# A change to a kernel

A Trainium2 kernel in raw Bass for eight cores. Each change is traced through the code before it is run; then its result is given, and at the end why.

## The inputs

The reference program's inputs, by name, type and shape, before any split over the cores:

~~~text
L0_attn_hidden_states: float32 [4, 2048, 2048]
L0_attn_Wq: float32 [2048, 2048]
L0_attn_bq: float32 [2048]
L0_attn_Wk: float32 [512, 2048]
L0_attn_bk: float32 [512]
L0_attn_Wv: float32 [512, 2048]
L0_attn_bv: float32 [512]
L0_attn_Wo: float32 [2048, 2048]
L0_ffn_down_w: float32 [2048, 1024]
L0_ffn_down_b: float32 [1024]
L0_ffn_up_w: float32 [1024, 2048]
L0_ffn_up_b: float32 [2048]
L0_ffn_router_w: float32 [2048, 8]
L0_ffn_router_b: float32 [8]
L0_ffn_shared_w1: float32 [1024, 1024]
L0_ffn_shared_b1: float32 [1024]
L0_ffn_shared_w2: float32 [1024, 1024]
L0_ffn_shared_b2: float32 [1024]
L0_ffn_core_w: float32 [2048, 2048]
L0_ffn_core_b: float32 [2048]
L0_ffn_e0_w1: float32 [1024, 1024]
L0_ffn_e0_b1: float32 [1024]
L0_ffn_e0_w2: float32 [1024, 1024]
L0_ffn_e0_b2: float32 [1024]
L0_ffn_e1_w1: float32 [1024, 2048]
L0_ffn_e1_b1: float32 [2048]
L0_ffn_e1_w2: float32 [2048, 1024]
L0_ffn_e1_b2: float32 [1024]
L0_ffn_e2_w1: float32 [1024, 3072]
L0_ffn_e2_b1: float32 [3072]
L0_ffn_e2_w2: float32 [3072, 1024]
L0_ffn_e2_b2: float32 [1024]
L0_ffn_e3_w1: float32 [1024, 4096]
L0_ffn_e3_b1: float32 [4096]
L0_ffn_e3_w2: float32 [4096, 1024]
L0_ffn_e3_b2: float32 [1024]
L0_ffn_e4_w1: float32 [1024, 1024]
L0_ffn_e4_b1: float32 [1024]
L0_ffn_e4_w2: float32 [1024, 1024]
L0_ffn_e4_b2: float32 [1024]
L0_ffn_e5_w1: float32 [1024, 2048]
L0_ffn_e5_b1: float32 [2048]
L0_ffn_e5_w2: float32 [2048, 1024]
L0_ffn_e5_b2: float32 [1024]
L0_ffn_e6_w1: float32 [1024, 3072]
L0_ffn_e6_b1: float32 [3072]
L0_ffn_e6_w2: float32 [3072, 1024]
L0_ffn_e6_b2: float32 [1024]
L0_ffn_e7_w1: float32 [1024, 4096]
L0_ffn_e7_b1: float32 [4096]
L0_ffn_e7_w2: float32 [4096, 1024]
L0_ffn_e7_b2: float32 [1024]
~~~

## The kernel

This version passes the check below. Parts that the changes do not touch are left out, as marked.

~~~python
import numpy as np
import ml_dtypes
import concourse.bass as bass
import concourse.mybir as mybir
from concourse.bass_utils import run_bass_kernel_spmd
F32 = mybir.dt.float32
BF16 = mybir.dt.bfloat16
I32 = mybir.dt.int32
AF = mybir.ActivationFunctionType
ALU = mybir.AluOpType
AX = mybir.AxisListType
HID = 2048
T = 1024
L = 1024
NE = 8
HE = [1024, 2048, 3072, 4096, 1024, 2048, 3072, 4096]
NCH = [h // 128 for h in HE]
CH_BASE = np.cumsum([0] + NCH).tolist()
NCH_TOT = sum(NCH)
# ... lines 20 to 26 stand in the diff
EX0 = 17
SW2 = EX0 + 2 * NG
UP0 = SW2 + 1
NBLK = UP0 + 2
# ... lines 31 to 34 left out
class Lane:
# ... lines 36 to 39 left out
    def after(self, *toks):
        for tok in toks:
            if tok is None:
                continue
            c, val = tok
            if self.seen.get(id(c), 0) >= val:
                continue
            self.seen[id(c)] = val
            self.q.append(lambda eng, h=c.h, val=val: eng.wait_ge(h, val))
    def do(self, fn, *toks):
        self.after(*toks)
        self.q.append(fn)
    def step(self, fn, *toks):
        self.after(*toks)
        c = self.count
        c.v += 1
        self.q.append(lambda eng, h=c.h: fn(eng).then_inc(h, 1))
        return (c, c.v)
    def dma(self, c, out, in_, *toks):
        self.after(*toks)
        c.v += 16
        self.q.append(lambda eng, h=c.h: eng.dma_start(out, in_).then_inc(h, 16))
        return (c, c.v)
    def branch(self, count):
# ... lines 64 to 75 stand in the diff
    def run(self, eng):
        for it in self.q:
            it(eng)
def build_nc():
    C = CAP
    nc = bass.Bass("TRN2", target_bir_lowering=False,
                   detect_race_conditions=False)
    def din(name, shape, dt=F32):
        return nc.dram_tensor(name, list(shape), dt, kind="ExternalInput")
    wts = din("wts", (NBLK, 4, 128, 2048))
# ... lines 86 to 88 left out
    bv_b = din("bv_b", (128, 512))
    down_b_t = din("down_b_t", (128, 8))
    up_b_t = din("up_b_t", (128, 16))
    core_b_t = din("core_b_t", (128, 16))
    b1_t = din("b1_t", (128, NCH_TOT + 8))
# ... lines 94 to 105 stand in the diff
        return stx.enter_context(nc.sbuf_tensor(name, list(shape), dt))
    def cnt(name):
        return Count(stx.enter_context(nc.semaphore(name)))
    bank = [stx.enter_context(nc.psum_tensor(f"bk{i}", [128, 512], F32))
            for i in range(8)]
    bankh = [b.bitcast(BF16) for b in bank]
    rA = sb("rA", (128, 16384), F32)
    rB = sb("rB", (128, 8192), F32)
    rC = sb("rC", (128, 8192), F32)
    rD = sb("rD", (128, 4096), F32)
    rE = sb("rE", (128, 4096), F32)
    rS = sb("rS", (128, 4096), F32)
    ms = sb("ms", (128, 6144), F32)
    smx = sb("smx", (128, 528), F32)
    def hv(t):
        return t[:].bitcast(BF16)
    slot = {
# ... lines 123 to 128 left out
    cin = {k: [cnt(f"c{k}_{q}") for q in range(4)] for k in slot}
    bqs = sb("bqs", (128, 16), F32)
    dbs = sb("dbs", (128, 8), F32)
    ubs = sb("ubs", (128, 16), F32)
    cbs = sb("cbs", (128, 16), F32)
# ... lines 134 to 153 stand in the diff
    kvaug = hv(smx)[:, 0:520]
    ksel = hv(smx)[:, 520:776]
    rws = smx[:, 0:512]
    def msl(a, n=512):
        return ms[:, a:a + n]
    cPE, cAC, cDV, cPO = cnt("cPE"), cnt("cAC"), cnt("cDV"), cnt("cPO")
    c_ld = cnt("c_ld")
    c_zf = cnt("c_zf")
# ... lines 162 to 166 left out
    c_ys = [cnt(f"c_ys{i}") for i in range(4)]
    c_ga = [cnt(f"c_ga{i}") for i in range(2)]
    c_rr = cnt("c_rr")
    c_out = cnt("c_out")
    pe, ac, dv, po, sp = Lane(cPE), Lane(cAC), Lane(cDV), Lane(cPO), Lane(None)
    def load(name, blk, *free):
        po.after(*free)
        return [po.dma(cin[name][q], slot[name][:, q * 2048:(q + 1) * 2048],
                       wts.ap()[blk, q]) for q in range(4)]
    bfree = [None] * 8
    def mm(o, lt, r, a, z, skip=False):
        return lambda e: e.matmul(o, lt, r, start=a, stop=z,
                                  skip_group_check=skip)
    def tp(o, i, idn):
        return lambda e: e.transpose(o, i, idn)
    def act(o, i, f, bias=None, scale=None):
        kw = {}
        if bias is not None:
            kw["bias"] = bias
        if scale is not None:
            kw["scale"] = scale
        return lambda e: e.activation(o, i, f, **kw)
    def tt(o, a, b, op):
        return lambda e: e.tensor_tensor(o, a, b, op)
    def ts(o, a, s1, s2, o1, o2=None):
        if o2 is None:
            return lambda e: e.tensor_scalar(o, a, s1, None, o1)
# ... lines 194 to 199 stand in the diff
        return lambda e: e.memset(o, val)
    wk, xb, wv = [], [[], [], [], []], []
    for q in range(4):
        cs = slice(q * 2048, (q + 1) * 2048)
        wk.append(po.dma(cin["D"][q], slot["D"][:, cs], wts.ap()[0, q]))
# ... lines 205 to 211 left out
    bkb, bvb = msl(0), msl(512)
    for s_, d_ in [(bk_b, bkb), (bv_b, bvb), (bq_t, bqs[:]), (down_b_t, dbs[:]),
                   (up_b_t, ubs[:]), (core_b_t, cbs[:]), (b1_t, b1s[:]),
                   (rb_b, rbb[:]), (cst_f, cf[:]), (cst_h, ch[:])]:
# ... lines 216 to 229 stand in the diff
        "p (s g c) -> p s g c", g=4, c=130)[:, :, :, 128:130]
    t_one = dv.step(mset(ones4d, 1.0))
    t1 = [msl(1024), msl(1536)]
    t2 = [msl(2048), msl(2560)]
# ... lines 234 to 238 left out
    def kv_evict(s, kb, vb, tk, tv):
        i = s % 2
        ring_free = t_kv[s - 8] if s >= 8 else None
        dv.after(t_ld)
        a = dv.step(tt(t1[i], bank[kb][:], bkb, ALU.add), tk)
        bfree[kb] = a
# ... lines 245 to 251 left out
        bfree[vb] = v
# ... lines 253 to 284 left out
    t_x2done = tvs[3]
# ... lines 286 to 289 left out
    for n, b in enumerate((3, 0, 1)):
        pe.after(*xb[b])
        for s4 in range(4):
            s = 4 + 4 * n + s4
            kb = 2 * (s % 3)
            toks = []
# ... lines 296 to 303 left out
            kv_evict(s, kb, kb + 1, toks[0], toks[1])
            while kv_next <= s - 3:
                kv_state(kv_next)
                kv_next += 1
# ... lines 308 to 319 stand in the diff
    wq[3] = load("C1", WQ0 + 3)
    wq[1] = load("A2", WQ0 + 1, t_x2done)
    wq[2] = load("A3", WQ0 + 2, t_x3done)
    OS = ["D", "E", "S", "B0"]
# ... lines 324 to 327 left out
    at = lambda th, h: slot[f"C{th}"][:, h * 512:(h + 1) * 512]
    rdn = [ms[0:48, 5120:5376].bitcast(BF16), ms[0:48, 5376:5632].bitcast(BF16)]
    rcp = ms[0:16, 5632:6144]
    bcs = [msl(0), msl(512)]
# ... lines 332 to 342 left out
        bfree[6] = bfree[7] = c
# ... lines 344 to 349 left out
    def den_mm(th, h):
# ... lines 351 to 353 left out
        f = mm(bank[6 + th][0:16, :], ksel[:, h * 16:h * 16 + 16], sq(th, h),
               h == 0, h == 15)
        return pe.step(f)
# ... lines 357 to 363 stand in the diff
    def attn_head(th, h):
        b = pe.step(mm(bank[5][:], sel[:, h * 128:(h + 1) * 128], rdn[th],
                       True, True), t_rd[th], t_sel, bfree[5])
        n = pe.step(mm(bank[4][:], kvaug[:, (h // 4) * 130:(h // 4) * 130 + 128],
# ... lines 368 to 375 stand in the diff
    t1_tok = [None, None]
    q_last = [None] * 4
    nq = 0
    for th in range(2):
        for f_ in range(16):
            bi = nq % 3
            i = nq % 2
            blk = f_ // 4
# ... lines 384 to 429 left out
    y1 = lambda th, oc: rA[:, th * 8192 + oc * 512:th * 8192 + oc * 512 + 512]
    x2b = lambda th, oc: slot[f"B{1 - th}"][:, oc * 512:(oc + 1) * 512]
    gx2 = lambda th, oc: slot[f"C{th}"][:, oc * 512:(oc + 1) * 512]
    xr = [[rA[:, 12288 + i * 512:12288 + (i + 1) * 512] for i in range(4)],
          [msl(1024 + i * 512) for i in range(4)]]
    S1 = [rA[:, 14336:14848], msl(4096)]
    S2 = [rA[:, 14848:15360], msl(4608)]
    sqt = [msl(3072), msl(3584)]
    mean, rstd = msl(0), msl(512)
# ... lines 439 to 441 left out
    t_stat = [None, None]
    t_x2 = [[None] * 16, [None] * 16]
    t_x2b = [[None] * 16, [None] * 16]
    t_gx2 = [[None] * 16, [None] * 16]
# ... lines 446 to 448 left out
    def ln_stats(s1, s2, toks, after_mean):
        a = pe.step(mm(bank[6][:], matf, s1, True, True), bfree[6], *toks)
        b = pe.step(mm(bank[7][:], matf, s2, True, True), bfree[7])
        c = dv.step(cp(mean, bank[6][:]), a, after_mean)
        d = dv.step(tt(rstd, mean, mean, ALU.mult), c)
# ... lines 454 to 460 stand in the diff
                    t_tmp[i])
        b = dv.step(tt(y1(th, oc), tmp[i], rstd, ALU.mult), a)
        t_tmp[i] = b
        t_x2[th][oc] = b
        t_x2b[th][oc] = ac.step(act(x2b(th, oc), y1(th, oc), AF.Copy), b,
                                wo_done[1][3] if th == 1 else t_at[1][15][0])
        t_gx2[th][oc] = ac.step(act(gx2(th, oc), y1(th, oc), AF.Gelu),
                                wo_done[th][3])
    nw = 0
    ys2 = [None, None]
    for th in range(2):
        for oc in range(16):
            bi = nw % 3
            blk = oc // 4
# ... lines 475 to 521 left out
    def router(th):
        pe.after(bfree[5], t_rw)
        for jc in range(16):
            q = jc % 4
            f = mm(bank[5][32 * q:32 * q + 32, :], rws[:, jc * 32:(jc + 1) * 32],
                   y1(th, jc), jc < 4, jc >= 12)
            pe.after(t_x2[th][jc])
# ... lines 529 to 534 stand in the diff
        for k in range(4):
            ti = 4 * th + k
            t_lgm[ti] = pe.step(mm(bank[4][:, ti * 8:(ti + 1) * 8],
# ... lines 538 to 542 left out
    dn_last = [None, None]
    nd = 0
    def down_tile(th, lc):
        nonlocal nd
        bi = nd % 3
        blk = lc // 4
        pe.after(bfree[bi], dn[blk][lc % 4])
        for jc in range(16):
            pe.after(t_x2b[th][jc])
            f = mm(bank[bi][:],
                   slot["DE"[blk]][:, (lc % 4) * 2048 + jc * 128:
                                   (lc % 4) * 2048 + jc * 128 + 128],
                   x2b(th, jc), jc == 0, jc == 15)
            if jc == 15:
                td = pe.step(f)
            else:
                pe.do(f)
        dn_last[blk] = td
        t_gT[th][lc] = ac.step(act(gT(th, lc), bank[bi][:], AF.Gelu,
                                   bias=dbs[:, lc:lc + 1]), td,
                               wo_done[1][2])
        bfree[bi] = t_gT[th][lc]
        nd += 1
        return td
    grow = lambda ti: hv(ms)[:, ti * 1024:(ti + 1) * 1024]
    t_gr = [None] * 8
    def grow_tile(ti):
        th, k = ti // 4, ti % 4
        bi = 6 + ti % 2
        pe.after(bfree[bi])
        for lc in range(8):
            t = pe.step(tp(bankh[bi][:, lc * 128:(lc + 1) * 128],
                           gT(th, lc)[:, k * 128:(k + 1) * 128], idb),
                        t_gT[th][lc])
        t_gr[ti] = dv.step(cp(grow(ti), bankh[bi][:]), t, t_lgm[7],
# ... lines 578 to 599 stand in the diff
        return ms[:, 5120 + i * 64:5184 + i * 64]
    def bc(a):
# ... lines 602 to 607 stand in the diff
    sm = ms[:, 5728:5736]
    p1 = ms[:, 5736:5744]
    t_e = ms[:, 5744:5752]
    sf = ms[:, 5752:5768]
# ... lines 612 to 616 left out
    def d1(fn, *toks):
        nonlocal t_r
        t_r = dv.step(fn, t_r, *toks)
        return t_r
# ... lines 621 to 623 left out
    def routing():
        nonlocal t_r
        d1(tt(lg, bank[4][:, 0:64], rbb[:], ALU.add), t_lgm[7], t_tmp[0], t_tmp[1])
        bfree[4] = t_r
# ... lines 628 to 645 left out
        for t in range(1, 9):
            d1(tt(cMf[:, t * 8:t * 8 + 8], cMf[:, t * 8 - 8:t * 8],
                  Mf[:, t * 8 - 8:t * 8], ALU.add))
        d1(cp(cM, cMf))
        d1(mset(M9, 0.0))
        tm = d1(cp(M9[:, 0:64], Mf))
# ... lines 652 to 664 stand in the diff
        d1(red(sf[:, 8:16], wk_, ALU.add))
        t_sl = d1(cp(slt[:], sf))
        d1(lambda e: e.tensor_reduce(ovm, ov, AX.X, ALU.max))
# ... lines 668 to 674 stand in the diff
        d1(tt(g1, g0, t_e, ALU.mult))
# ... lines 676 to 691 stand in the diff
    nsh = 0
    for hc in range(8):
        for th in range(2):
            bi = nsh % 3
            pe.after(bfree[bi], sw1[hc // 2])
            for lc in range(8):
# ... lines 698 to 702 left out
                if lc == 7:
                    tz = pe.step(f)
                else:
                    pe.do(f)
            t_Us[th][hc] = ac.step(act(Us(th, hc), bank[bi][:], AF.Gelu,
                                       bias=b1s[:, NCH_TOT + hc:NCH_TOT + hc + 1]),
                                   tz, t_d1)
            bfree[bi] = t_Us[th][hc]
            nsh += 1
# ... lines 712 to 717 stand in the diff
            c_sc.v += 16
            def scat(e, ti=ti, k=k):
                return e.indirect_dma_start(
                    xg.ap(), bass.IndirectOffsetOnAxis(
                        ap=slt[:, k * 8 + ti:k * 8 + ti + 1], axis=0),
# ... lines 723 to 867 stand in the diff
                        pe.do(f)
                dst = Yacc[yb][0:m, lh * 512:(lh + 1) * 512]
                if g == 0:
                    t = dv.step(cp(dst, bank[bi][0:m, :]), tm, t_ydma[yb])
                else:
                    t = dv.step(tt(dst, dst, bank[bi][0:m, :], ALU.add), tm,
# ... lines 874 to 910 stand in the diff
    f_y = [cnt(f"f_y{i}") for i in range(4)]
    for ln in (pe, ac, dv, po, sp):
        ln.after(t_fl)
    kept = [ln.branch(c) for ln, c in ((pe, fPE), (ac, fAC), (dv, fDV),
# ... lines 915 to 921 stand in the diff
        lf = list(t_land)
        nzz = 0
        def fload(blk):
            po.after(w_free)
# ... lines 926 to 937 stand in the diff
                    pe.after(fb[bi], tok)
                    for lc in range(8):
                        t = pe.step(tp(bankh[bi][:, lc * 128:lc * 128 + m],
# ... lines 941 to 947 stand in the diff
                    xt.append(fb[bi])
                ya = {}
                for g in range(HE[e] // 1024):
                    gi = GROUPS.index((e, g))
                    ck = fload(EX0 + 2 * gi)
                    us = []
                    for hc in range(8):
                        bi = nzz % 3
                        nzz += 1
                        pe.after(fb[bi], ck[hc // 2], *xt)
# ... lines 958 to 970 stand in the diff
                        us.append(u)
                    xt_free = w_free
                    ck = fload(EX0 + 2 * gi + 1)
                    for lh in range(2):
                        for i, (r, m) in enumerate(tl):
                            bi = 3 + nzz % 3
                            nzz += 1
# ... lines 978 to 984 stand in the diff
                                else:
                                    pe.do(f)
                            dst = Yacc[i][0:m, lh * 512:(lh + 1) * 512]
                            if g == 0:
                                t = dv.step(cp(dst, bank[bi][0:m, :]), w_free, yf[i])
                            else:
                                t = dv.step(tt(dst, dst, bank[bi][0:m, :], ALU.add),
                                            w_free, ya[(i, lh)])
                            fb[bi] = t
# ... lines 994 to 1000 stand in the diff
            ln.after(*yf)
            ln.after(*[t for t in fb if t is not None and t[0] in (fDV, fAC)])
# ... lines 1003 to 1056 stand in the diff
        for k in range(4):
            ti = 4 * th + k
            pe.after(t_acc[ti])
            for lc in range(8):
# ... lines 1061 to 1068 left out
                if k == 3:
# ... lines 1070 to 1072 left out
                    else:
                        bfree[lc] = dv.step(ts(moeT(th, lc), bank[lc][:], 0.1, None,
                                               ALU.mult), t, t_lastmm)
                    t_mo[th][lc] = bfree[lc]
        if th == 0:
# ... lines 1078 to 1115 stand in the diff
                    tu = pe.step(f)
                else:
                    pe.do(f)
            ty = dv.step(stt(y1(th, oc), bank[bi][:], bsum[:, oc:oc + 1],
# ... lines 1120 to 1128 left out
            else:
                s1t = dv.step(tt(S1[th], S1[th], y1(th, oc), ALU.add), ty, s1t)
                s2t = po.step(tt(S2[th], S2[th], sqt[i], ALU.add), tq2, s2t)
                t_sqt[i] = s2t
            nu += 1
# ... lines 1134 to 1146 stand in the diff
        def _(e):
            pe.run(e)
        @blk.scalar
        def _(e):
            ac.run(e)
        @blk.vector
        def _(e):
            dv.run(e)
        @blk.gpsimd
        def _(e):
            po.run(e)
        @blk.sync
        def _(e):
# ... lines 1160 to 1166 left out
def _stage_weights(inp):
# ... lines 1168 to 1188 left out
    col = lambda a: f(a.reshape(-1, 128).T)
# ... lines 1190 to 1195 left out
    m["b1_t"] = f(np.concatenate([col(g(f"e{e}_b1")) for e in range(NE)]
                                 + [col(g("shared_b1"))], axis=1))
    m["b2all"] = f(np.stack([g(f"e{e}_b2") for e in range(NE)] + [g("shared_b2")]))
    rw = np.zeros((128, 16, 32), np.float32)
    rw[:, :, 0:8] = g("router_w").reshape(16, 128, 8).transpose(1, 0, 2)
# ... lines 1201 to 1216 stand in the diff
    h[:, 128:256] = np.triu(np.ones((128, 128)), 1)
    h[:, 256:384] = 1.0
    m["cst_h"] = h.astype(ml_dtypes.bfloat16)
    s = np.zeros((48, 16, 128), np.float32)
# ... lines 1221 to 1246 left out
~~~

## The check

Each version is built for the chip and then run in the instruction-level simulator with its race detector on. The run must end, and the outputs must be finite and agree with the reference within bounds. A version can fail by a data race, a semaphore race, a deadlock, NaN or inf, wrong values, a read of memory that it has not written, or a refusal by the build. The simulator fills memory that was never written with NaN and refuses most reads of bytes that still belong to an earlier tile.

## Change 1, to the kernel above

~~~diff
--- before.py
+++ after.py
@@ -20,7 +20,10 @@
 EPS_ATTN = 1e-6
 EPS_LN = 1e-5
 CAP = [448, 320, 256, 192, 448, 320, 256, 192]
-STRIDE = 1032
+BASE = np.cumsum([0] + CAP).tolist()
+MAIN = BASE[NE]
+OVER = (MAIN + np.cumsum([0] + [1025 - c for c in CAP])).tolist()
+ROWS = OVER[NE]
 GROUPS = [(e, g) for e in range(NE) for g in range(HE[e] // 1024)]
 NG = len(GROUPS)
 WQ0, WO0, DN0, SW1, CO0 = 2, 6, 10, 12, 13
@@ -64,12 +67,12 @@
         kept = (self.q, self.seen, self.count)
         self.q, self.seen, self.count = [], dict(self.seen), count
         return kept
-    def join(self, kept, flag):
+    def join(self, kept, flag, over=True):
         body = self.q
         self.q, self.seen, self.count = kept
         def run_if(eng):
             reg = eng.value_load(flag)
-            with eng.If(reg > 0):
+            with eng.If(reg > 0 if over else reg < 1):
                 for it in body:
                     it(eng)
         self.q.append(run_if)
@@ -94,12 +97,12 @@
     b2all = din("b2all", (9, L))
     rw32 = din("rw32", (128, 512))
     rb_b = din("rb_b", (128, 64))
-    cst_f = din("cst_f", (128, 488))
+    cst_f = din("cst_f", (128, 472))
     cst_h = din("cst_h", (128, 384), BF16)
     sel_h = din("sel_h", (48, 2048), BF16)
     out = nc.dram_tensor("out", [HID, T], F32, kind="ExternalOutput")
-    xg = nc.dram_tensor("xg", [NE * STRIDE, L], BF16, kind="Internal")
-    yd = nc.dram_tensor("yd", [NE * STRIDE, L], F32, kind="Internal")
+    xg = nc.dram_tensor("xg", [ROWS, L], BF16, kind="Internal")
+    yd = nc.dram_tensor("yd", [ROWS, L], F32, kind="Internal")
     import contextlib
     stx = contextlib.ExitStack()
     def sb(name, shape, dt):
@@ -134,20 +137,22 @@
     bsum = sb("bsum", (128, 16), F32)
     b1s = sb("b1s", (128, NCH_TOT + 8), F32)
     rbb = sb("rbb", (128, 64), F32)
-    cf = sb("cf", (128, 488), F32)
+    cf = sb("cf", (128, 472), F32)
     ch = sb("ch", (128, 384), BF16)
     epsc = sb("epsc", (128, 1), F32)
     wc = sb("wc", (128, 256), BF16)
     gat = sb("gat", (128, 16), F32)
     slt = sb("slt", (128, 16), I32)
     flg = sb("flg", (128, 1), I32)
+    zt = sb("zt", (128, 512), BF16)
     matf = cf[:, 0:128]
     selr = cf[:, 128:136]
     w8c = cf[:, 136:200]
     nct = cf[:, 200:264]
     sbase = cf[:, 264:336]
     capc = cf[:, 336:344]
-    wct = cf[:, 344:472]
+    capb = cf[:, 344:408]
+    dlt = cf[:, 408:472]
     idb = ch[:, 0:128]
     trib = ch[:, 128:256]
     oneb = ch[:, 256:384]
@@ -194,6 +199,8 @@
         return lambda e: e.tensor_scalar(o, a, s1, s2, o1, o2)
     def stt(o, a, s, b, o1, o2):
         return lambda e: e.scalar_tensor_tensor(o, a, s, b, o1, o2)
+    def recip(o, i):
+        return lambda e: e.reciprocal(o, i)
     def cp(o, i):
         return lambda e: e.tensor_copy(o, i)
     def mset(o, val):
@@ -216,14 +223,12 @@
         t_ld = sp.dma(c_ld, d_, s_.ap())
     sel = ms[0:48, 4096:5120].bitcast(BF16)
     t_sel = sp.dma(c_sel, sel, sel_h.ap())
-    zy = rC[:, 0:1024]
-    zt = hv(rC)[:, 0:1024]
     dv.do(mset(epsc[:, 0:1], EPS_LN))
-    t_zm = dv.step(mset(zy, 0.0))
-    for e in range(NE):
-        for r0 in range(0, C[e], 128):
-            t_zf = sp.dma(c_zf, xg.ap()[e * STRIDE + r0:e * STRIDE + r0 + 128, :],
-                          zt, t_zm)
+    wc3 = wc[:].rearrange("p (t k) -> p t k", k=32)
+    t_w0 = dv.step(mset(wc[:], 0.0))
+    t_w0 = dv.step(mset(wc3[:, :, 8:16], 10.0), t_w0)
+    t_w0 = dv.step(mset(wc3[:, :, 16:17], 1.0), t_w0)
+    t_zm = dv.step(mset(zt[:], 0.0))
     skr = [hv(rB)[:, i * 512:(i + 1) * 512] for i in range(8)]
     vr = [hv(rB)[:, 4096 + i * 520:4096 + (i + 1) * 520] for i in range(8)]
     ones4d = hv(rB)[:, 4096:4096 + 8 * 520].rearrange(
@@ -308,12 +313,10 @@
             if s == 7:
                 t_x3done = toks[1]
     t_kvw = toks[1]
-    sp.after(t_x2done)
-    for e in range(NE):
-        for r0 in range(C[e], STRIDE, 128):
-            m = min(128, STRIDE - r0)
-            t_zf = sp.dma(c_zf, yd.ap()[e * STRIDE + r0:e * STRIDE + r0 + m, :],
-                          zy[0:m, :])
+    sp.after(t_kvw, t_zm)
+    for r0 in range(0, MAIN, 128):
+        for a in (0, 512):
+            t_zf = sp.dma(c_zf, xg.ap()[r0:r0 + 128, a:a + 512], zt[:])
     QS = ["S", "A2", "A3", "C1"]
     wq = [None] * 4
     wq[0] = load("S", WQ0)
@@ -357,7 +360,7 @@
     def rden(th, tok):
         a = dv.step(ts(rcp, bank[6 + th][0:16, :], EPS_ATTN, None, ALU.add), tok)
         bfree[6 + th] = a
-        b = dv.step(lambda e: e.reciprocal(rcp, rcp), a)
+        b = dv.step(recip(rcp, rcp), a)
         c = dv.step(cp(rdn[th][0:16, :], rcp), b)
         t_rd[th] = dv.step(tt(rdn[th][32:48, :], rcp, rdn[th][0:16, :],
                               ALU.subtract), c)
@@ -368,8 +371,8 @@
                        sq(th, h), True, True), bfree[4])
         c = ac.step(act(bcs[h % 2], bank[5][:], AF.Copy), b, t_bcs[h % 2])
         bfree[5] = c
-        t = dv.step(tt(at(th, h), bank[4][:], bcs[h % 2], ALU.mult), n, c, t_zf,
-                    q_last[3])
+        t = dv.step(tt(at(th, h), bank[4][:], bcs[h % 2], ALU.mult), n, c,
+                    q_last[3] if th else None)
         bfree[4] = t_bcs[h % 2] = t
         return n, t
     t_at = [[None] * 16, [None] * 16]
@@ -454,7 +457,7 @@
         e = dv.step(tt(rstd, bank[7][:], rstd, ALU.subtract), b, d)
         bfree[6], bfree[7] = c, e
         f = ac.step(act(rstd, rstd, AF.Sqrt, bias=epsc[:, 0:1]), e)
-        return dv.step(lambda en: en.reciprocal(rstd, rstd), f), b
+        return dv.step(recip(rstd, rstd), f), b
     def ln1_tile(th, oc):
         i = oc % 2
         a = dv.step(tt(tmp[i], y1(th, oc), mean, ALU.subtract), t_stat[th],
@@ -529,6 +532,7 @@
             tr = pe.step(f)
         t_lg[th] = dv.step(cp(lgt[th], bank[5][:]), tr)
         bfree[5] = t_lg[th]
+        return tr
     def logits(th):
         if th == 0:
             pe.after(bfree[4])
@@ -578,22 +582,22 @@
                            t_tmp[0], t_tmp[1])
         bfree[bi] = t_gr[ti]
     router(0)
-    for lc in range(2):
-        down_tile(0, lc)
+    down_tile(0, 0)
     t_stat[1], _ = ln_stats(S1[1], S2[1], ys2[1], t_tmp[1])
-    for oc in range(16):
-        ln1_tile(1, oc)
+    down_tile(0, 1)
     logits(0)
-    for lc in range(2, 8):
+    down_tile(0, 2)
+    for lc in range(3, 8):
+        for oc in range(3 * lc - 9, 3 * lc - 6):
+            ln1_tile(1, oc)
         t_d0 = down_tile(0, lc)
-    router(1)
+    ln1_tile(1, 15)
+    t_rtd = router(1)
     sw1 = load("B1", SW1, t_d0)
     down_tile(1, 4)
     logits(1)
     for lc in (5, 6, 7):
         down_tile(1, lc)
-    co = [None] * 4
-    co[0] = load("E", CO0, dn_last[1])
     def r3(a):
         return a.rearrange("p (t e) -> p t e", e=8)
     def rt(i):
@@ -602,6 +606,7 @@
         return a.unsqueeze(2).to_broadcast((128, 8, 8))
     lg, e1, mk1, lg2, mk2, wk_, pr, Mf = [rt(i) for i in range(8)]
     sl = ms[:, 5632:5704]
+    ge = ms[:, 5936:6000]
     m1 = ms[:, 5704:5712]
     m2 = ms[:, 5712:5720]
     mx = ms[:, 5720:5728]
@@ -652,13 +657,16 @@
         pe.do(mm(bank[3][:, 0:72], oneb, cM, True, False), tm, bfree[3])
         tr = pe.step(mm(bank[3][:, 0:72], trib, M9, False, True))
         d1(red(sm, pr, ALU.add), x)
-        d1(lambda e: e.reciprocal(sm, sm))
+        d1(recip(sm, sm))
         d1(tt(p1, t_e, sm, ALU.mult), x2)
         d1(tt(p1, p1, sm, ALU.subtract))
         x3 = ac.step(act(t_e, p1, AF.Exp), t_r)
         d1(tt(sl, bank[3][:, 0:72], sbase, ALU.add), tr)
         d1(tt(ov, bank[3][:, 64:72], capc, ALU.subtract))
         bfree[3] = t_r
+        d1(tt(ge, sl[:, 0:64], capb, ALU.is_ge))
+        d1(tt(ge, ge, dlt, ALU.mult))
+        d1(tt(sl[:, 0:64], sl[:, 0:64], ge, ALU.add))
         d1(tt(wk_, mk1, sl[:, 0:64], ALU.mult))
         d1(red(sf[:, 0:8], wk_, ALU.add))
         d1(tt(wk_, mk2, sl[:, 0:64], ALU.mult))
@@ -668,7 +676,7 @@
         d1(ts(ovm, ovm, 0.0, None, ALU.max))
         t_fl = d1(cp(flg[:], ovm))
         d1(ts(sm, t_e, 1.0, None, ALU.add), x3)
-        d1(lambda e: e.reciprocal(sm, sm))
+        d1(recip(sm, sm))
         g0 = gat[:, 0:8]
         g1 = gat[:, 8:16]
         d1(ts(g0, sm, 10.0, None, ALU.mult))
@@ -676,16 +684,13 @@
         d1(tt(r3(e1), r3(mk1), bc(g0), ALU.mult))
         d1(tt(r3(wk_), r3(mk2), bc(g1), ALU.mult))
         d1(tt(e1, e1, wk_, ALU.add))
-        wc3 = wc[:].rearrange("p (t k) -> p t k", k=32)
-        d1(cp(wc3[:, :, 8:24], wct.rearrange("p (t k) -> p t k", k=16)))
-        t_wc = d1(ts(wc3[:, :, 0:8], r3(e1), -1.0, 10.0, ALU.mult, ALU.add))
+        t_wc = d1(ts(wc3[:, :, 0:8], r3(e1), -1.0, 10.0, ALU.mult, ALU.add), t_w0)
         return t_sl, t_fl, t_wc
     for ti in range(4):
         grow_tile(ti)
     t_sl, t_fl, t_wc = routing()
     for lc in range(4):
         t_d1 = down_tile(1, lc)
-    co[1] = load("D", CO0 + 1, dn_last[0])
     Us = lambda th, hc: slot["B0"][:, th * 4096 + hc * 512:
                                    th * 4096 + (hc + 1) * 512]
     t_Us = [[None] * 8, [None] * 8]
@@ -712,6 +717,18 @@
         if hc in (1, 3, 5, 7):
             grow_tile(4 + hc // 2)
     t_sh1 = tz
+    Rr = hv(smx)[:, 0:1024]
+    po.dma(c_rr, Rr[8:17, :], b2all.ap(), t_rtd)
+    f_z = cnt("f_z")
+    po.after(t_fl, t_zf)
+    kept = po.branch(None)
+    t_fz = None
+    for r0 in range(MAIN, ROWS, 128):
+        m = min(128, ROWS - r0)
+        for a in (0, 512):
+            t_fz = po.dma(f_z, xg.ap()[r0:r0 + m, a:a + 512], zt[0:m, :])
+    po.after(t_fz)
+    po.join(kept, flg[0:1, 0:1])
     for ti in range(8):
         for k in range(2):
             po.after(t_gr[ti], t_sl, t_zf)
@@ -723,145 +740,157 @@
                     grow(ti), None).then_inc(c_sc.h, 16)
             po.do(scat)
     t_sc = (c_sc, c_sc.v)
-    CS = ["E", "D", "B1", "E"]
-    co[2] = load("B1", CO0 + 2, t_sh1)
+    HALF = [("E", 0), ("E", 1), ("B1", 0), ("B1", 1), ("S", 0)]
+    CORE_HALF = ("S", 1)
+    stream = []
+    for g in range(NG):
+        stream += [(EX0 + 2 * g + k, h) for k in range(2) for h in range(2)]
+    stream += [(b, h) for b in (SW2, UP0, UP0 + 1) for h in range(2)]
+    hslot = lambda h: slot[h[0]][:, h[1] * 4096:(h[1] + 1) * 4096]
+    have = {}
+    def load_half(key, hs, *free):
+        po.after(*free)
+        toks = [po.dma(cin[hs[0]][2 * hs[1] + q],
+                       hslot(hs)[:, q * 2048:(q + 1) * 2048],
+                       wts.ap()[key[0], 2 * key[1] + q]) for q in range(2)]
+        have[key] = (hslot(hs), toks, hs)
+    npos = 0
+    def stream_into(hs, *free):
+        nonlocal npos
+        if npos < len(stream):
+            load_half(stream[npos], hs, *free)
+            npos += 1
+    def used(key, tok):
+        stream_into(have[key][2], tok)
+    stream_into(HALF[0], dn_last[1])
+    stream_into(HALF[1], dn_last[1])
+    stream_into(HALF[2], t_sh1)
+    stream_into(HALF[3], t_sh1)
+    stream_into(HALF[4], t_sh1, *t_gr)
+    load_half((CO0, 0), CORE_HALF, t_sh1, *t_gr)
     t_yc = [[None] * 16, [None] * 16]
-    co_last = [None] * 4
+    t_co = [None]
     nco = 0
-    for oc in range(16):
-        blk = oc // 4
-        for th in range(2):
-            bi = nco % 3
-            pe.after(bfree[bi], co[blk][oc % 4])
-            for jc in range(16):
-                pe.after(t_gx2[th][jc])
-                f = mm(bank[bi][:],
-                       slot[CS[blk]][:, (oc % 4) * 2048 + jc * 128:
-                                     (oc % 4) * 2048 + jc * 128 + 128],
-                       gx2(th, jc), jc == 0, jc == 15)
-                if jc == 15:
-                    tc = pe.step(f)
-                else:
-                    pe.do(f)
-            t_yc[th][oc] = dv.step(tt(y1(th, oc), y1(th, oc), bank[bi][:],
-                                      ALU.add), tc, t_x2b[th][oc], t_gx2[th][oc])
-            bfree[bi] = t_yc[th][oc]
-            nco += 1
-        if oc % 4 == 3:
-            co_last[blk] = tc
-        if oc == 3:
-            co[3] = load("E", CO0 + 3, co_last[0])
-    RING = ["B1", "E", "C0", "C1"]
-    ring_free = [co_last[2], co_last[3], co_last[3], co_last[3]]
-    order = [(0, 0)]
-    for g in range(1, NG):
-        order += [(g, 0), (g - 1, 1)]
-    order.append((NG - 1, 1))
-    wex = {}
-    npos = 0
-    def next_load(blk):
-        nonlocal npos
-        s = npos % 4
-        npos += 1
-        return s, load(RING[s], blk, ring_free[s])
+    nx = 0
+    def core_tile():
+        nonlocal nco, nx
+        oc, th = nco // 2, nco % 2
+        key = (CO0 + oc // 4, (oc % 4) // 2)
+        w, ck, _hs = have[key]
+        bi = 6 + nx % 2
+        nx += 1
+        pe.after(bfree[bi], ck[oc % 2])
+        for jc in range(16):
+            pe.after(t_gx2[th][jc])
+            f = mm(bank[bi][:], w[:, (oc % 2) * 2048 + jc * 128:
+                                  (oc % 2) * 2048 + jc * 128 + 128],
+                   gx2(th, jc), jc == 0, jc == 15)
+            if jc == 15:
+                tc = pe.step(f)
+            else:
+                pe.do(f)
+        t_yc[th][oc] = dv.step(tt(y1(th, oc), y1(th, oc), bank[bi][:], ALU.add),
+                               tc, t_x2b[th][oc], t_gx2[th][oc])
+        bfree[bi] = t_yc[th][oc]
+        nco += 1
+        t_co[0] = tc
+        if nco % 4 == 0:
+            h = nco // 4
+            if h < 8:
+                load_half((CO0 + h // 2, h % 2), CORE_HALF, tc)
+            else:
+                stream_into(CORE_HALF, tc)
     landing = [hv(ms)[:, 8192 + i * 1024:8192 + (i + 1) * 1024] for i in range(4)]
     Yacc = [msl(i * 1024, 1024) for i in range(4)]
-    XgT = lambda b, lc, n: slot["S"][:, b * 4096 + lc * 512:b * 4096 + lc * 512 + n]
-    Ub = lambda b, hc, a, n: slot["D"][:, b * 4096 + hc * 512 + a:
-                                       b * 4096 + hc * 512 + a + n]
+    XgT = lambda lc, n: slot["D"][:, lc * 512:lc * 512 + n]
+    Ub = lambda hc, a, n: slot["D"][:, 4096 + hc * 512 + a:4096 + hc * 512 + a + n]
     def tiles(e):
         return [(r0, min(128, C[e] - r0)) for r0 in range(0, C[e], 128)]
     nland = 0
     t_land = [t_r, t_r, t_r, t_r]
-    land_of = {}
+    landed = {}
     def xg_load(e):
         nonlocal nland
+        landed[e] = []
         for r0, m in tiles(e):
             i = nland % 4
             nland += 1
             tok = sp.dma(c_lx[i], landing[i][0:m, :],
-                         xg.ap()[e * STRIDE + r0:e * STRIDE + r0 + m, :],
+                         xg.ap()[BASE[e] + r0:BASE[e] + r0 + m, :],
                          t_sc, t_land[i])
-            land_of[(e, r0)] = (i, tok)
-            t_land[i] = None
-            xg_tr_plan.setdefault(e, []).append((r0, m, i, tok))
-    xg_tr_plan = {}
-    xgt_free = [t_sh1, t_sh1]
+            landed[e].append((r0, m, i, tok))
+    xgt_free = dn_last[0]
     t_xgt = {}
-    ntr = 0
-    def xg_transpose(e, last_gr):
-        nonlocal ntr
-        b = e % 2
+    def xg_transpose(e):
+        nonlocal nx
         toks = []
-        for r0, m, i, tok in xg_tr_plan[e]:
-            bi = 6 + ntr % 2
-            ntr += 1
+        for r0, m, i, tok in landed[e]:
+            bi = 6 + nx % 2
+            nx += 1
             pe.after(bfree[bi], tok)
             for lc in range(8):
                 t = pe.step(tp(bankh[bi][:, lc * 128:lc * 128 + m],
                                landing[i][0:m, lc * 128:(lc + 1) * 128],
                                idb[0:m, 0:m]))
             t_land[i] = t
-            dst = slot["S"][:, b * 4096:(b + 1) * 4096].rearrange(
+            dst = slot["D"][:, 0:4096].rearrange(
                 "p (l n) -> p l n", n=512)[:, :, r0:r0 + m]
             src = bankh[bi].rearrange("p (l n) -> p l n", n=128)[:, :, 0:m]
-            c = dv.step(cp(dst, src), t, xgt_free[b], *last_gr)
+            c = dv.step(cp(dst, src), t, xgt_free)
             bfree[bi] = c
             toks.append(c)
         t_xgt[e] = toks
-    u_free = [co_last[1], co_last[1]]
-    t_U = {}
+    u_free = dn_last[0]
+    t_U = [None] * 8
     nz = 0
     nm = 0
     def gemm1(gi):
-        nonlocal nz
+        nonlocal nz, xgt_free
         e, g = GROUPS[gi]
-        s, ck = wex[(gi, 0)]
         for hc in range(8):
+            key = (EX0 + 2 * gi, hc // 4)
+            w, ck, _hs = have[key]
             bi = nz % 3
             nz += 1
-            pe.after(bfree[bi], ck[hc // 2], *t_xgt[e])
+            pe.after(bfree[bi], ck[(hc % 4) // 2], *t_xgt[e])
             for lc in range(8):
-                a = (hc // 2) * 2048 + lc * 256 + (hc % 2) * 128
-                f = mm(bank[bi][:, 0:C[e]], slot[RING[s]][:, a:a + 128],
-                       XgT(e % 2, lc, C[e]), lc == 0, lc == 7)
+                a = ((hc % 4) // 2) * 2048 + lc * 256 + (hc % 2) * 128
+                f = mm(bank[bi][:, 0:C[e]], w[:, a:a + 128], XgT(lc, C[e]),
+                       lc == 0, lc == 7)
                 if lc == 7:
                     tz = pe.step(f)
                 else:
                     pe.do(f)
+            if hc % 4 == 3:
+                used(key, tz)
             col = CH_BASE[e] + g * 8 + hc
-            t_U[(gi, hc)] = ac.step(act(Ub(gi % 2, hc, 0, C[e]),
-                                        bank[bi][:, 0:C[e]], AF.Gelu,
-                                        bias=b1s[:, col:col + 1]),
-                                    tz, u_free[gi % 2])
-            bfree[bi] = t_U[(gi, hc)]
-        ring_free[s] = tz
-        if g == HE[e] // 1024 - 1:
-            xgt_free[e % 2] = tz
+            t_U[hc] = ac.step(act(Ub(hc, 0, C[e]), bank[bi][:, 0:C[e]], AF.Gelu,
+                                  bias=b1s[:, col:col + 1]), tz, u_free)
+            bfree[bi] = t_U[hc]
+        xgt_free = tz
     t_ydma = [t_sc, t_sc, t_sc, t_sc]
     ytile = {}
     ny = 0
     t_y = {}
     def gemm2(gi):
-        nonlocal nm, ny
+        nonlocal nm, ny, u_free
         e, g = GROUPS[gi]
-        last = g == HE[e] // 1024 - 1
-        s, ck = wex[(gi, 1)]
         if g == 0:
             for r0, m in tiles(e):
                 ytile[(e, r0)] = ny % 4
                 ny += 1
         for lh in range(2):
+            key = (EX0 + 2 * gi + 1, lh)
+            w, ck, _hs = have[key]
             for r0, m in tiles(e):
                 bi = 3 + nm % 3
                 nm += 1
                 yb = ytile[(e, r0)]
-                pe.after(bfree[bi], ck[2 * lh], ck[2 * lh + 1])
+                pe.after(bfree[bi], *ck)
                 for hc in range(8):
-                    a = (2 * lh + hc // 4) * 2048 + (hc % 4) * 512
-                    pe.after(t_U[(gi, hc)])
-                    f = mm(bank[bi][0:m, :], Ub(gi % 2, hc, r0, m),
-                           slot[RING[s]][:, a:a + 512], hc == 0, hc == 7)
+                    pe.after(t_U[hc])
+                    f = mm(bank[bi][0:m, :], Ub(hc, r0, m),
+                           w[:, hc * 512:hc * 512 + 512], hc == 0, hc == 7)
                     if hc == 7:
                         tm = pe.step(f)
                     else:
@@ -874,37 +903,44 @@
                                 t_y[(yb, lh)])
                 bfree[bi] = t
                 t_y[(yb, lh)] = t
-        ring_free[s] = tm
-        u_free[gi % 2] = tm
-        return last
+            used(key, tm)
+        u_free = tm
     def y_store(e):
         for r0, m in tiles(e):
             yb = ytile[(e, r0)]
-            t_ydma[yb] = sp.dma(c_ys[yb],
-                                yd.ap()[e * STRIDE + r0:e * STRIDE + r0 + m, :],
+            t_ydma[yb] = sp.dma(c_ys[yb], yd.ap()[BASE[e] + r0:BASE[e] + r0 + m, :],
                                 Yacc[yb][0:m, :], t_y[(yb, 0)], t_y[(yb, 1)])
+            if r0 == 0:
+                t_row0[e] = t_ydma[yb]
+    t_row0 = {}
+    def zero_row(e):
+        return po.dma(c_rr, Rr[e:e + 1, :], yd.ap()[BASE[e]:BASE[e] + 1, :],
+                      t_row0[e])
     xg_load(0)
-    xg_transpose(0, ())
+    xg_transpose(0)
     xg_load(1)
-    for idx, (gi, kind) in enumerate(order):
-        blk = EX0 + 2 * gi + kind
-        wex[(gi, kind)] = next_load(blk)
-        e, g = GROUPS[gi]
-        ng = HE[e] // 1024
-        if kind == 0:
-            gemm1(gi)
-            if g == ng - 1 and e + 1 < NE:
-                xg_transpose(e + 1, ())
-                if e + 2 < NE:
-                    xg_load(e + 2)
-        else:
-            if gemm2(gi):
-                y_store(e)
-    t_lastmm = u_free[(NG - 1) % 2]
-    sw2s, sw2 = next_load(SW2)
-    up0s, up0 = next_load(UP0)
-    up1s, up1 = next_load(UP0 + 1)
+    for gi, (e, g) in enumerate(GROUPS):
+        last = g == HE[e] // 1024 - 1
+        gemm1(gi)
+        if last and e + 1 < NE:
+            xg_transpose(e + 1)
+            if e + 2 < NE:
+                xg_load(e + 2)
+        if HE[e] > 2048:
+            core_tile()
+        gemm2(gi)
+        if last:
+            y_store(e)
+            if e:
+                zero_row(e - 1)
+        if HE[e] > 2048:
+            core_tile()
+    t_lastmm = u_free
     t_yall = list(t_ydma)
+    while nco < 32:
+        core_tile()
+    while npos < len(stream):
+        stream_into(HALF[0])
     fPE, fAC, fDV = cnt("fPE"), cnt("fAC"), cnt("fDV")
     f_w = [cnt(f"f_w{q}") for q in range(4)]
     f_x = [cnt(f"f_x{i}") for i in range(4)]
@@ -915,7 +951,7 @@
                                        (po, None), (sp, None))]
     def beyond():
         fb = list(bfree)
-        w_free = t_lastmm
+        w_free = t_co[0]
         xt_free = None
         uf = None
         yf = list(t_yall)
@@ -926,12 +962,12 @@
             return [po.dma(f_w[q], slot["C1"][:, q * 2048:(q + 1) * 2048],
                            wts.ap()[blk, q]) for q in range(4)]
         for e in range(NE):
-            for c0 in range(C[e], STRIDE, 512):
-                n = min(512, STRIDE - c0)
+            for c0 in range(0, 1025 - C[e], 512):
+                n = min(512, 1025 - C[e] - c0)
                 tl = [(r, min(128, n - r)) for r in range(0, n, 128)]
                 xt = []
                 for i, (r, m) in enumerate(tl):
-                    row = e * STRIDE + c0 + r
+                    row = OVER[e] + c0 + r
                     tok = sp.dma(f_x[i], landing[i][0:m, :],
                                  xg.ap()[row:row + m, :], lf[i])
                     bi = 6 + i % 2
@@ -941,7 +977,7 @@
                                        landing[i][0:m, lc * 128:(lc + 1) * 128],
                                        idb[0:m, 0:m]))
                     lf[i] = t
-                    dst = slot["S"][:, 0:4096].rearrange(
+                    dst = slot["D"][:, 0:4096].rearrange(
                         "p (l n) -> p l n", n=512)[:, :, r:r + m]
                     src = bankh[bi].rearrange("p (l n) -> p l n", n=128)[:, :, 0:m]
                     fb[bi] = dv.step(cp(dst, src), t, xt_free, t_lastmm)
@@ -958,13 +994,13 @@
                         for lc in range(8):
                             a = (hc // 2) * 2048 + lc * 256 + (hc % 2) * 128
                             f = mm(bank[bi][:, 0:n], slot["C1"][:, a:a + 128],
-                                   XgT(0, lc, n), lc == 0, lc == 7)
+                                   XgT(lc, n), lc == 0, lc == 7)
                             if lc == 7:
                                 w_free = pe.step(f)
                             else:
                                 pe.do(f)
                         col = CH_BASE[e] + g * 8 + hc
-                        u = ac.step(act(Ub(0, hc, 0, n), bank[bi][:, 0:n], AF.Gelu,
+                        u = ac.step(act(Ub(hc, 0, n), bank[bi][:, 0:n], AF.Gelu,
                                         bias=b1s[:, col:col + 1]), w_free, uf,
                                     t_lastmm)
                         fb[bi] = u
@@ -978,7 +1014,7 @@
                             pe.after(fb[bi], ck[2 * lh], ck[2 * lh + 1], *us)
                             for hc in range(8):
                                 a = (2 * lh + hc // 4) * 2048 + (hc % 4) * 512
-                                f = mm(bank[bi][0:m, :], Ub(0, hc, r, m),
+                                f = mm(bank[bi][0:m, :], Ub(hc, r, m),
                                        slot["C1"][:, a:a + 512], hc == 0, hc == 7)
                                 if hc == 7:
                                     w_free = pe.step(f)
@@ -994,7 +1030,7 @@
                             ya[(i, lh)] = t
                     uf = w_free
                 for i, (r, m) in enumerate(tl):
-                    row = e * STRIDE + c0 + r
+                    row = OVER[e] + c0 + r
                     yf[i] = sp.dma(f_y[i], yd.ap()[row:row + m, :],
                                    Yacc[i][0:m, :], ya[(i, 0)], ya[(i, 1)])
         for ln in (pe, dv, po, ac):
@@ -1003,54 +1039,54 @@
     beyond()
     for ln, k in zip((pe, ac, dv, po, sp), kept):
         ln.join(k, flg[0:1, 0:1])
-    Rr = slot["C1"][:, 0:1024]
-    coef = slot["C1"][0:17, 1024:2048]
-    gb = [[rS[:, i * 2048:i * 2048 + 1024], rS[:, i * 2048 + 1024:i * 2048 + 2048]]
-          for i in range(2)]
-    t_R1 = po.dma(c_rr, Rr[8:17, :], b2all.ap(), t_lastmm)
-    phr = yd.ap().rearrange("(e s) l -> e s l", s=STRIDE)[:, 0, :]
+    coef = slot["C0"][0:17, 1024:2048]
+    gb = [[msl(i * 2048, 1024), msl(i * 2048 + 1024, 1024)] for i in range(2)]
     po.after(*t_yall)
-    t_R = po.dma(c_rr, Rr[0:8, :], phr)
     pe.after(t_wc, bfree[7])
     for ti in range(8):
         t = pe.step(tp(bankh[7][0:32, ti * 128:(ti + 1) * 128],
                        wc[:, ti * 32:(ti + 1) * 32], idb))
-    t_co = dv.step(cp(coef, bankh[7][0:17, :]), t, t_lastmm)
-    bfree[7] = t_co
+    t_cf = dv.step(cp(coef, bankh[7][0:17, :]), t, t_co[0])
+    bfree[7] = t_cf
     accb = [hv(ms)[:, 8192 + i * 1024:8192 + (i + 1) * 1024] for i in range(4)]
     t_acc = [None] * 8
-    gb_free = [xgt_free[0], xgt_free[0]]
+    gb_free = [[], []]
     accb_free = [t_land[i] for i in range(4)]
+    t_cps = []
     def combine(ti):
         b = ti % 2
-        po.after(gb_free[b], xgt_free[1], *t_yall)
-        for k in range(2):
-            c_ga[b].v += 16
-            def gath(e, k=k):
-                return e.indirect_dma_start(
-                    gb[b][k], None, yd.ap(), bass.IndirectOffsetOnAxis(
-                        ap=slt[:, k * 8 + ti:k * 8 + ti + 1], axis=0)
-                ).then_inc(c_ga[b].h, 16)
-            po.do(gath)
-        tg = (c_ga[b], c_ga[b].v)
+        tg = (c_ga[b], 32 * (ti // 2 + 1))
         a = ac.step(act(gb[b][0], gb[b][0], AF.Copy, scale=gat[:, ti:ti + 1]), tg)
         t_acc[ti] = dv.step(stt(accb[ti % 4], gb[b][1], gat[:, 8 + ti:9 + ti],
                                 gb[b][0], ALU.mult, ALU.add), a, tg,
                             accb_free[ti % 4])
-        gb_free[b] = t_acc[ti]
+    def gathers(src):
+        for ti in range(8):
+            b = ti % 2
+            if ti >= 2:
+                po.after(t_acc[ti - 2])
+            for k in range(2):
+                def gath(e, ti=ti, b=b, k=k):
+                    return e.indirect_dma_start(
+                        gb[b][k], None, src, bass.IndirectOffsetOnAxis(
+                            ap=slt[:, k * 8 + ti:k * 8 + ti + 1], axis=0)
+                    ).then_inc(c_ga[b].h, 16)
+                po.do(gath)
     moeT = lambda th, lc: slot["D"][:, th * 4096 + lc * 512:
                                     th * 4096 + (lc + 1) * 512]
     t_mo = [[None] * 8, [None] * 8]
+    t_R = [zero_row(NE - 1)]
     for ti in range(4):
         combine(ti)
     for th in range(2):
         for lc in range(8):
-            pe.after(bfree[lc], sw2[lc // 2])
+            w, ck, _hs = have[(SW2, lc // 4)]
+            pe.after(bfree[lc], ck[(lc % 4) // 2])
             for hc in range(8):
-                a = (lc // 2) * 2048 + hc * 256 + (lc % 2) * 128
-                pe.do(mm(bank[lc][:], slot[RING[sw2s]][:, a:a + 128], Us(th, hc),
+                a = ((lc % 4) // 2) * 2048 + hc * 256 + (lc % 2) * 128
+                pe.do(mm(bank[lc][:], w[:, a:a + 128], Us(th, hc),
                          hc == 0, False), t_Us[th][hc])
-        pe.after(t_R, t_R1, t_co)
+        pe.after(*t_R, t_cf)
         for lc in range(8):
             pe.do(mm(bank[lc][:], Rr[0:17, lc * 128:(lc + 1) * 128],
                      coef[:, th * 512:(th + 1) * 512], False, False))
@@ -1078,38 +1114,47 @@
             for ti in range(4, 8):
                 combine(ti)
     t_sh2 = t
-    S1 = [msl(0), msl(512)]
-    S2 = [msl(1024), msl(1536)]
-    sqt = [msl(2048), msl(2560)]
-    mean, rstd = msl(3072), msl(3584)
+    for over, src in ((True, yd.ap()), (False, yd.ap()[0:MAIN, :])):
+        kept = po.branch(None)
+        gathers(src)
+        po.join(kept, flg[0:1, 0:1], over)
+    cfl = lambda i: rC[:, i * 512:(i + 1) * 512]
+    S1 = [cfl(2), cfl(3)]
+    S2 = [cfl(4), cfl(5)]
+    sqt = [cfl(6), cfl(7)]
+    mean, rstd = cfl(8), cfl(9)
     tmp4 = [rB[:, i * 512:(i + 1) * 512] for i in range(8)]
     t_bs = dv.step(tt(bsum[:], ubs[:], cbs[:], ALU.add))
     t_sqt = [None, None]
     t_tm = [t_sh2] * 8
     ls = [None, None]
     t_stat = [None, None]
-    def ln2_tile(th, oc):
+    def ln2_sub(th, oc, ln):
         i = (th * 16 + oc) % 8
-        a = po.step(tt(tmp4[i], y1(th, oc), mean, ALU.subtract), t_stat[th], t_tm[i])
-        b = dv.step(tt(y1(th, oc), tmp4[i], rstd, ALU.mult), a)
+        return ln.step(tt(tmp4[i], y1(th, oc), mean, ALU.subtract), t_stat[th],
+                       t_tm[i])
+    def ln2_mul(th, oc, ln, a):
+        i = (th * 16 + oc) % 8
+        b = ln.step(tt(y1(th, oc), tmp4[i], rstd, ALU.mult), a, t_stat[th])
         t_tm[i] = b
         sp.dma(c_out, out.ap()[oc * 128:(oc + 1) * 128, th * 512:(th + 1) * 512],
                y1(th, oc), b)
         return b
-    ups = [(up0s, up0), (up1s, up1)]
     nu = 0
-    dv.after(*t_yall)
-    ac.after(*t_yall)
-    po.after(*t_yall)
+    subs = {}
+    dv.after(t_co[0])
+    ac.after(t_co[0])
+    po.after(t_co[0])
+    t_l2 = []
     for th in range(2):
         for oc in range(16):
             bi = nu % 5
             i = oc % 2
-            s, ck = ups[oc // 8]
-            pe.after(bfree[bi], ck[(oc % 8) // 2])
+            w, ck, _hs = have[(UP0 + oc // 8, (oc % 8) // 4)]
+            pe.after(bfree[bi], ck[(oc % 4) // 2])
             for lc in range(8):
-                a = ((oc % 8) // 2) * 2048 + lc * 256 + (oc % 2) * 128
-                f = mm(bank[bi][:], slot[RING[s]][:, a:a + 128], moeT(th, lc),
+                a = ((oc % 4) // 2) * 2048 + lc * 256 + (oc % 2) * 128
+                f = mm(bank[bi][:], w[:, a:a + 128], moeT(th, lc),
                        lc == 0, lc == 7)
                 pe.after(t_mo[th][lc])
                 if lc == 7:
@@ -1134,13 +1179,27 @@
             if th == 1:
                 if oc == 0:
                     t_stat[0], _ = ln_stats(S1[0], S2[0], ls[0], None)
-                else:
-                    tl_ = ln2_tile(0, oc - 1)
+                k = oc - 3
+                if k >= 0:
+                    t_l2.append(ln2_mul(0, k, dv, subs[k]))
+                k = oc - 1
+                if k >= 0:
+                    subs[k] = ln2_sub(0, k, dv if k % 4 == 3 else po)
         ls[th] = (s1t, s2t)
-    tl_ = ln2_tile(0, 15)
-    t_stat[1], _ = ln_stats(S1[1], S2[1], ls[1], tl_)
+    subs[15] = ln2_sub(0, 15, dv)
+    for k in (13, 14, 15):
+        t_l2.append(ln2_mul(0, k, dv, subs[k]))
+    pe.after(*t_l2[-1:])
+    t_stat[1], _ = ln_stats(S1[1], S2[1], ls[1], t_l2[-1])
     for oc in range(16):
-        ln2_tile(1, oc)
+        if oc % 3 == 2:
+            ln2_mul(1, oc, po, ln2_sub(1, oc, po))
+        else:
+            subs[oc] = ln2_sub(1, oc, dv)
+            if oc % 3 == 1:
+                for k in (oc - 1, oc):
+                    ln2_mul(1, k, dv, subs[k])
+    ln2_mul(1, 15, dv, subs[15])
     sp.after((c_out, c_out.v))
     with nc.Block("all") as blk:
         @blk.tensor
@@ -1201,16 +1260,18 @@
     m["rw32"] = rw.reshape(128, 512)
     m["rb_b"] = f(np.broadcast_to(np.tile(g("router_b"), 8), (128, 64)))
     cost = np.array([2 * 1024 * h for h in HE], np.float32) * np.float32(1e-7)
-    cf = np.zeros((128, 488), np.float32)
+    cf = np.zeros((128, 472), np.float32)
     cf[:, 0:128] = 1.0 / 2048
     for q in range(4):
         for e in range(8):
             cf[32 * q + e, 128 + e] = 1.0
     cf[:, 136:200] = np.tile(8.0 - np.arange(8), 8)
     cf[:, 200:264] = np.tile(-cost, 8)
-    cf[:, 264:336] = np.tile(np.arange(8) * STRIDE + 1.0, 9)
-    cf[:, 336:344] = np.array(CAP) - 1.0
-    cf[:, 344:472] = np.tile(np.r_[np.full(8, 10.0), 1.0, np.zeros(7)], 8)
+    base, cap, over = np.array(BASE[:8]), np.array(CAP), np.array(OVER[:8])
+    cf[:, 264:336] = np.tile(base + 1.0, 9)
+    cf[:, 336:344] = cap - 1.0
+    cf[:, 344:408] = np.tile(base + cap, 8)
+    cf[:, 408:472] = np.tile(over - base - cap, 8)
     m["cst_f"] = cf
     h = np.zeros((128, 384), np.float32)
     h[:, 0:128] = np.eye(128)
~~~

### Trace

1. Hunks in order:
- Constants: STRIDE goes; BASE, MAIN, OVER, ROWS come.
- `join` gains `over`.
- `cst_f` and `cf` shrink to 472; `xg`, `yd` have ROWS rows; new `zt`, `capb`, `dlt`; `recip` helper.
- `wc` is preset early; `xg` is filled from `zt`; the `yd` fill is gone.
- `attn_head` drops `t_zf` and keeps `q_last[3]` only for th 1.
- Down tiles interleave with `ln1_tile(1, ...)`; `router` returns its token.
- Routing adds `ge`. `Rr` moves to `smx`; `f_z` guards a conditional fill.
- Weights stream in halves over E, B1, S0, with core weights in S1; core tiles use banks 6/7. XgT and Ub are single buffers in D.
- `beyond` uses OVER rows; gathers move to two branches; `coef` moves from C1 to C0, and S1, S2, sqt, mean, rstd move to rC; LN2's split over DVE and Pool changes.

2. Row maps. CAP sums to 2432, so MAIN = 2432 = 19·128 and the last fill covers rows 2304 to 2431 exactly. ROWS = 2432 + 8200 − 2432 = 8200; the conditional fill ends with m = 8200 − 8192 = 8. For e = 0, a token at position p gets sl = p + 1. `ge` fires at sl ≥ 448 and adds 2432 − 448, so sl 448 lands on OVER[0]. The largest, 1024, lands at OVER[0] + 576, inside its 577 rows. The flag is total − (cap − 1) > 0, i.e. total ≥ cap, exactly when some sl reaches base + cap. Flag and addresses agree, so `yd.ap()[0:MAIN, :]` is in bounds when the flag is 0.

3. Is any `xg` row read unwritten? Main rows: SP fills, and Pool waits `t_zf` before scatter. Over rows: `po.after(t_fz)` is inside the branch ahead of the scatters. `zt` is memset at `t_zm`, which SP waits for. `yd`: every main row is stored by `y_store`, over rows by `beyond`; row BASE[e] is the first row of tile 0. Nothing reads an unstored row.

4. Space. Large buffers: 65536 + 2·32768 + 3·16384 + 24576 + 2112 = 206912 bytes. Small: 64+32+64+64+64+672+256+1888+768+4+512+64+64+4+1024 = 5544. The total is 212456 against about 212,800, leaving about 340. Rounding the two 4-byte tensors to 32 adds 56. It fits on the printed allocations; builder constants are unseen.

5. `ge = ms[:, 5936:6000]` sits inside 6144, but lines 612 to 616 place other small tensors after 5768 and are left out. Named needs there (72 fp32, two bf16 rows of 72, ov, ovm) fit in 5768 to 5936. This is not settled by a printed line.

6. Attention: `at(0, h)` now omits `q_last[3]`. That token guards C1, which th 1 still waits for. The C0 write waits `n`, a PE step; the Trainium skill's TensorE page says matmuls complete in program order, so earlier PE reads of C0 are finished. The old `zy` in rC is gone, so `t_zf` has nothing to guard.

7. Down and LN1: lc = 3 does oc 0 to 2, lc = 5 does 6 to 8, lc = 7 does 12 to 14, then 15. All sixteen precede `router(1)`. `ln_stats` for th 1 depends only on `ys2[1]`, bank frees and `t_tmp[1]`, all issued before, so no queue cycle arises. B1 is reloaded after `t_d0` of lc 7, the last x2b(0) read.

8. `Rr` in smx: the writer at rows 8:17 waits `t_rtd`, router(1)'s last matmul, the last reader of `rws`. `zero_row(e)` waits `t_row0[e]`. Nine DMAs share `c_rr`, but only the full 144 is waited on, so partial completions cannot meet it. The fp32 to bf16 cast is issued from Pool, as the DMA page asks.

9. Stream. NG = 20, so 80 + 6 = 86 halves. Five are loaded at first; each of 80 `used` calls loads one more (npos 85); the core's last half loads key 85 into S1. Key 5 enters E0 after key 0's `tz`; key 42 enters B1_0 after key 37; key 84 enters S0 after key 79. Use order (gemm1 halves 0, 1, then gemm2 lh 0, 1) is stream order. S held gT: the first loads wait `t_sh1, *t_gr`, its last readers. E waits `dn_last[1]`. Each reload of a half waits a PE token later than the PE's wait on the same cin semaphore.
Offsets: gemm1 hc 5 gives half 1, quarter 0, columns 128 on; gemm2 `hc * 512` over 4096 equals the old layout; core `(oc % 2) * 2048` likewise.

10. Core tiles: e 2, 3, 6, 7 have 14 groups, 28 tiles, then 4 more make 32. Each fourth reloads S1 after `tc`. Banks 6/7 alternate with transposes through `bfree`.

11. Single buffers: D is first written after `dn_last[0]`, which is down_tile(1,3). Transpose e+1 waits `xgt_free = tz`; Ub writes wait `u_free = tm`. Both are nonlocal. Landing: load e+2 comes after transpose e+1, so every slot's token is current. SP order is load(e+2), then store(e); neither waits for something behind it.

12. Does Pool stall in a cycle? `zero_row(e-1)` waits a store issued by SP before `y_store(e)`, depending on gemm work whose weights were queued earlier. No cycle.

13. `beyond`: C1 holds gx2(1), so `w_free = t_co[0]`, read after all 32 tiles. D writes wait `t_lastmm`. All rely on tokens outside the branch or inside it only.

14. Gathers: gb overlays Yacc; Pool waits `*t_yall`, and `yf` inside the branch. ti 0 needs 32 on c_ga[0], ti 2 needs 64, ti 6 needs 128. Gather ti waits `t_acc[ti - 2]`, after the consumer passed its wait. Only one of the two branches runs, so counts are not doubled. t_acc[4] and later come after th 0's transposes, which need only t_acc 0 to 3: no cycle.

15. rC tail: coef is fp32 columns 512 to 1023, S1 starts at 1024, rstd ends at 5120. C0 and C1 readers are done at `t_co[0]`, waited by DVE, ACT and Pool; `beyond`'s C1 readers precede its final waits.

16. LN2: oc 3 multiplies k 0 and subtracts k 2; oc 15 multiplies 12 and subtracts 14; then 15, and multiplies 13 to 15. tmp4 slot of k 8 waits multiply 0, already issued. `mean` is rewritten only after `t_l2[-1]`, a DVE token behind all sixteen multiplies, each having waited its subtract, including Pool's. th 1: Pool takes 2, 5, 8, 11, 14; DVE pairs through 13, then 15 alone. Own-engine dependencies carry waits.

17. `wc`: columns 8:16 ten, 16 one, rest zero, equal to the old `wct`; columns 0:8 follow with `t_w0`.

18. No fault follows from the printed lines. The riskiest new access is the gather into Yacc's bytes, closed by `po.after(*t_yall)`. What remains is the tight SBUF sum and the unseen neighbours of `ge`. The forecast is a pass.

Verdict before the run: it passes the check (chance of passing: 84 in 100).

### Result

The version passed the check. It also gave the right result on a Trainium2 chip.

## Why change 1 passed

A near version failed with a data race:

~~~text
RaceCondition: Single-core race (core 0)
WRITE(rC) without proper synchronization with prior op READ(rC) which is PE instruction #1477, but this WRITE is only synchronized with PE instructions through #1458.
Prior Instruction I-1693 :  PE Matmult out=[dt.float32@bk0_set:[[512, 128], [1, 512]]] in=[dt.bfloat16@rC_set+9216:[[16384, 128], [1, 512]], dt.bfloat16@rD_set+4352:[[8192, 128], [1, 128]]] start_tensor_calc=False stop_tensor_calc=False tile_size=(128, 128) tile_position=(0, 0) 
Current Instruction I-14327 : DVE Reciprocal out=[dt.float32@rC_set+4608:[[8192, 128], [1, 512]]] in=[dt.float32@rC_set+4608:[[8192, 128], [1, 512]]]  update:S[cDV]++1
~~~

From that version to this one (the hunks that bear on the fault; 11 others are left out):

~~~diff
--- before.py
+++ after.py
@@ -200,4 +200,6 @@
     def stt(o, a, s, b, o1, o2):
         return lambda e: e.scalar_tensor_tensor(o, a, s, b, o1, o2)
+    def recip(o, i):
+        return lambda e: e.reciprocal(o, i)
     def cp(o, i):
         return lambda e: e.tensor_copy(o, i)
@@ -456,5 +458,5 @@
         bfree[6], bfree[7] = c, e
         f = ac.step(act(rstd, rstd, AF.Sqrt, bias=epsc[:, 0:1]), e)
-        return dv.step(lambda en: en.reciprocal(rstd, rstd), f), b
+        return dv.step(recip(rstd, rstd), f), b
     def ln1_tile(th, oc):
         i = oc % 2
~~~

The easiest break is LN2 scratch moving into rC while queued operations look names up late. `step` stores `fn`, and `run` calls it only after `build_nc` has executed `mean, rstd = cfl(8), cfl(9)`. In the near version, `lambda en: en.reciprocal(rstd, rstd)` therefore uses the last `rstd`, even for LN1. The code decides this.

The message fits. The DVE Reciprocal touches `rC_set+4608`, which is 9·512. The PE read at bf16 offset 9216 is the same byte, 18432, in C1. With `rD_set+4352` = 2·2048 + 256 and bank 0 (18 % 3), it is likely the output projection for th 1, oc 2, reading `at(1, 2)`. A write synchronized only through #1458 is likely LN1's th 0 reciprocal.

`recip(rstd, rstd)` evaluates both operands when queued, so LN1 keeps `msl(512)` and LN2 gets `cfl(9)`. LN2's use of rC comes after `dv.after(t_co[0])`.

The earlier passing kernel had the same lambda, but its last `rstd` was `msl(3584)`. That address kept the stray access out of rC. Why its LN1 values stayed within bounds is not shown; an LN1 deviation near one is likely, not run. The `rcp` and `sm` uses of the helper guard against a rebinding that no printed line shows.

The trace in hindsight. The forecast was right, but the decisive point was missed. Step 1 lists the `recip` helper and no later step asks when its operands are bound. Step 15 clears the rC tail by readers being "done at `t_co[0]`", which holds here only because LN1's reciprocal no longer follows the rebound name. Recomputed counts hold: 8200 rows, 212456 bytes, 86 halves, 28 core tiles, 128 on `c_ga[0]`. Step 5 rested on left-out lines, and step 9's "S held gT" on an unprinted definition. The pass settles the SBUF sum and shows no fault from `ge`'s neighbours.

To carry over. When a name captured by a queued lambda is rebound to another buffer, check which value each earlier queued operation uses when the queue finally runs, and whether its operands were bound as arguments.
